# A change to a kernel

A Trainium2 kernel in Tile for eight cores. Each change is traced through the code before it is run; then its result is given, and at the end why.

## The reference

~~~python
import numpy as np
import jax
import jax.numpy as jnp
def _softmax(x, axis=-1):
    return jax.nn.softmax(x, axis=axis)
def _gelu(x):
    return jax.nn.gelu(x, approximate=True)
def _silu(x):
    return jax.nn.silu(x)
def _sigmoid(x):
    return jax.nn.sigmoid(x)
def _layernorm(x, axis=-1, eps=1e-5):
    m = jnp.mean(x, axis=axis, keepdims=True)
    v = jnp.var(x, axis=axis, keepdims=True)
    return (x - m) / jnp.sqrt(v + eps)
def _scatter_add(tgt, idx, src, axis=0):
    return tgt.at[idx].add(src)
def _segment_sum(src, seg, n):
    return jax.ops.segment_sum(src, seg, n)
kernel_name = 'mk_conv_preact_d1_conv_nhwc128_34a615'
def setup_float32(seed: int = 0):
    np.random.seed(seed)
    _w = jnp.asarray
    def _rec_inputs():
        import jax
        import jax.numpy as jnp
        _gk = jax.random.key(0)
        x = -1.904e-05 + 0.9999 * jax.random.normal(jax.random.fold_in(_gk, 1), (8, 200, 288, 128), jnp.float32)
        return x
    x = _rec_inputs()
    def _L0_conv_setup():
        import jax, jax.numpy as jnp
        import numpy as np
        B, N, L, D, K = (8, 200, 288, 128, 128)
        key = jax.random.key(0)
        ks = jax.random.split(key, 6)
        s = 1.0 / np.sqrt(D)
        return {'X': jax.random.normal(ks[0], (B, N, L, D), dtype=jnp.float32), 'pattern': jax.random.normal(ks[1], (K, D), dtype=jnp.float32), 'Wq': jax.random.normal(ks[2], (D, D), dtype=jnp.float32) * s, 'bq': jax.random.normal(ks[3], (D,), dtype=jnp.float32) * s, 'Wk': jax.random.normal(ks[4], (D, D), dtype=jnp.float32) * s, 'bk': jax.random.normal(ks[5], (D,), dtype=jnp.float32) * s}
    _L0_conv_all = _L0_conv_setup()
    _L0_conv_in = {k: v for k, v in _L0_conv_all.items() if k in ('pattern', 'Wq', 'bq', 'Wk', 'bk', )}
    del _L0_conv_all
    return {
        "x": x,
        "L0_conv_pattern": _L0_conv_in["pattern"],
        "L0_conv_Wq": _L0_conv_in["Wq"],
        "L0_conv_bq": _L0_conv_in["bq"],
        "L0_conv_Wk": _L0_conv_in["Wk"],
        "L0_conv_bk": _L0_conv_in["bk"],
    }
def reference_float32(x, L0_conv_pattern, L0_conv_Wq, L0_conv_bq, L0_conv_Wk, L0_conv_bk):
    import jax
    import jax.numpy as jnp
    def _L0_conv_ref(X, pattern, Wq, bq, Wk, bk):
        import jax, jax.numpy as jnp
        import numpy as np
        B, N, L, D, K = (8, 200, 288, 128, 128)
        pat_k = pattern @ Wk.T + bk
        qry = jnp.einsum('bnld,ed->bnle', X, Wq) + bq
        temperature = jnp.sqrt(jnp.asarray(D, dtype=X.dtype))
        weight = jnp.einsum('kd,bnld->bnlk', pat_k, qry) / temperature
        weight = jax.nn.softmax(weight, axis=3)
        w_X = jnp.einsum('bnlk,kd->bnld', weight, pattern)
        return w_X
    def _gn(v, G=32, eps=1e-5):
        B_, H_, W_, C_ = v.shape
        g = v.reshape(B_, H_, W_, G, C_ // G)
        m = jnp.mean(g, axis=(1, 2, 4), keepdims=True)
        s = jnp.var(g, axis=(1, 2, 4), keepdims=True)
        return ((g - m) / jnp.sqrt(s + eps)).reshape(v.shape)
    def _ln_c(v, eps=1e-6):
        m = jnp.mean(v, axis=-1, keepdims=True)
        s = jnp.var(v, axis=-1, keepdims=True)
        return (v - m) / jnp.sqrt(s + eps)
    def _ln_t(v, eps=1e-5):
        m = jnp.mean(v, axis=-1, keepdims=True)
        s = jnp.var(v, axis=-1, keepdims=True)
        return (v - m) / jnp.sqrt(s + eps)
    def _to_tokens(v):
        B_, H_, W_, C_ = v.shape
        return v.reshape(B_, H_ * W_, C_)
    def _from_tokens(t, like):
        return t.reshape(like.shape)
    x = x + _L0_conv_ref(_gn(x), L0_conv_pattern, L0_conv_Wq, L0_conv_bq, L0_conv_Wk, L0_conv_bk)
    return x
_drawn_inputs = setup_float32
def setup_float32(seed=0):
    import zlib
    import numpy as np
    out = dict(_drawn_inputs(seed))
    spreads = {}
    factors = {'L0_conv_bq': 4.64, 'L0_conv_bk': 8.0}
    for name, (base, spread) in spreads.items():
        noise = np.random.default_rng([zlib.crc32(name.encode()), seed]).standard_normal(out[name].shape)
        drawn = base * np.exp(spread * noise) if base else spread * noise
        out[name] = jnp.asarray(drawn.astype(out[name].dtype))
    for name, factor in factors.items():
        out[name] = (out[name] * factor).astype(out[name].dtype)
    return out
def setup_inputs():
    return {k: jnp.asarray(v).astype(jnp.bfloat16) for k, v in setup_float32(0).items()}
def reference(**inputs):
    out = reference_float32(**{k: v.astype(jnp.float32) for k, v in inputs.items()})
    return jax.tree.map(lambda v: v.astype(jnp.bfloat16), out)
~~~

## The kernel

This version passes the check below.

~~~python
import concourse.bass as bass
from concourse import mybir
from concourse.masks import make_identity
from concourse.libnrt import (
    PhysicalAddress,
    get_dma_mask_from_physical,
    logical_to_physical_core_id,
)
BF = mybir.dt.bfloat16
F32 = mybir.dt.float32
ACTF = mybir.ActivationFunctionType
ALU = mybir.AluOpType
AX = mybir.AxisListType
CORES = 8
ALL = [list(range(CORES))]
B, TOK, D, K = 8, 57600, 128, 128
LOC = TOK // CORES
NT = LOC // 128
LEFT = LOC - NT * 128
NG = 32
EPS = 1e-5
CH = [8] * 7
SYNC = mybir.DependencyInfo(mybir.DependencyClass.Sync, mybir.DependencyReason.DATA)
def input_shard_spec():
    return {}
def _route(arm, to_rank):
    rank = arm.logical % CORES
    dst = logical_to_physical_core_id(arm.logical - rank + to_rank, arm.node_id_4, trn_type="TRN2")
    pa = PhysicalAddress.from_phys(dst, node_id=arm.node_id_4)
    return dict(
        pid=pa.pnc,
        routing_id=pa.rid,
        dma_engine_mask=get_dma_mask_from_physical(arm.pa.phys, dst),
    )
def _lanes_into(arm, from_rank):
    rank = arm.logical % CORES
    src = logical_to_physical_core_id(arm.logical - rank + from_rank, arm.node_id_4, trn_type="TRN2")
    return bin(get_dma_mask_from_physical(src, arm.pa.phys)).count("1")
def kernel(tc, ins, outs):
    nc = tc.nc
    out = outs[0].rearrange("b h w d -> b (h w) d")
    xin = ins["x"].rearrange("b h w d -> b (h w) d")
    pid = nc.sync.partition_id()
    is0 = pid == 0
    not0 = pid != 0
    is1 = pid == 1
    lbase = nc.sync.snap(pid * LOC + NT * 128)
    base = nc.sync.snap(pid * LOC)
    from contextlib import ExitStack
    with ExitStack() as es:
        const = es.enter_context(tc.sbuf_pool(name="const", bufs=1))
        xpool = es.enter_context(tc.sbuf_pool(name="xpool", bufs=5))
        spool = es.enter_context(tc.sbuf_pool(name="spool", bufs=3))
        work = es.enter_context(tc.sbuf_pool(name="work", bufs=4))
        lpool = es.enter_context(tc.sbuf_pool(name="land", bufs=5))
        small = es.enter_context(tc.sbuf_pool(name="small", bufs=2))
        ps1 = es.enter_context(tc.psum_pool(name="ps1", bufs=1))
        ps2 = es.enter_context(tc.psum_pool(name="ps2", bufs=2))
        class InOrder:
            def __init__(self, engine):
                self.engine = engine
            def __getattr__(self, name):
                verb = getattr(self.engine, name)
                return lambda *args, **kwargs: tc.keep_in_program_order(verb(*args, **kwargs))
        PE, ACT, DVE = InOrder(nc.tensor), InOrder(nc.scalar), InOrder(nc.vector)
        misc = ps1.tile([128, 512], F32, name="misc")
        nmp_of = [misc[:, 64 * (i + 1) : 64 * (i + 2)].bitcast(BF) for i in range(2)]
        z_of = [misc[:, 8 * i : 8 * i + 4] for i in range(2)]
        gms = ps1.tile([128, 512], F32, name="gm")
        gm_of = [gms[:, 256 * i : 256 * i + 129] for i in range(2)]
        pr, px = misc[:, 256 : 256 + 2 * NG], misc[:, 384:386]
        x_tiles, stats, gathered, sums, mines = {}, {}, {}, {}, {}
        pushes = []
        def load(s, t0, t1, after=None):
            if t0 == 0:
                x_tiles[s] = xpool.tile([128, NT, D], BF, name="x")
            src = xin[s, bass.ds(base, NT * 128), :].rearrange("(p t) d -> p t d", p=128)
            for q in range(t0, t1, 14):
                t = slice(q, min(q + 14, t1))
                one = nc.sync.dma_start(out=x_tiles[s][:, t], in_=src[:, t])
                if after is not None:
                    tc.add_manual_dep(one.ins, after.ins.name, SYNC, reason="load order")
        def load_left(s):
            h, i = divmod(s, 4)
            nc.sync.dma_start(out=xl[32 * i : 32 * i + 32, h, :], in_=xin[s, bass.ds(lbase, LEFT), :])
        def load_piece(s, p):
            if p == 0:
                x_tiles[s] = xpool.tile([128, NT, D], BF, name="x")
            t = slice(8 * p, 8 * p + 8)
            src = xin[s, bass.ds(base, NT * 128), :].rearrange("(p t) d -> p t d", p=128)
            nc.sync.dma_start(out=x_tiles[s][:, t], in_=src[:, t], cond=not0)
            stage = spool.tile([128, 8, D], BF, name="stage")
            src0 = xin[s, 0 : NT * 128, :].rearrange("(p t) d -> p t d", p=128)
            nc.sync.dma_start(out=stage[:], in_=src0[:, t], cond=is1)
            pushes.append((x_tiles[s][:, t], stage))
        nc.scalar.preload_act_table_set("natural_log_exp_and_others")
        load(0, 0, NT)
        wq = const.tile([128, 128], BF, name="wq")
        wk = const.tile([128, 128], BF, name="wk")
        pat = const.tile([128, 128], BF, name="pat")
        bqb = const.tile([128, 1], BF, name="bqb")
        bkb = const.tile([128, 1], BF, name="bkb")
        nc.scalar.dma_start(out=wq[:], in_=ins["L0_conv_Wq"][:, :])
        nc.scalar.dma_start(out=wk[:], in_=ins["L0_conv_Wk"][:, :])
        nc.scalar.dma_start(out=pat[:], in_=ins["L0_conv_pattern"][:, :])
        nc.scalar.dma_start(out=bqb[:], in_=ins["L0_conv_bq"][:].rearrange("(d o) -> d o", o=1))
        nc.scalar.dma_start(out=bkb[:], in_=ins["L0_conv_bk"][:].rearrange("(d o) -> d o", o=1))
        xl = const.tile([128, 2, D], BF, name="xl")
        load_left(0)
        load_left(1)
        load(1, 0, 35)
        ones = const.tile([128, 128], BF, name="ones")
        DVE.memset(ones[:], 1.0)
        ident = const.tile([128, 128], BF, name="ident")
        make_identity(nc, ident[:])
        ident32 = const.tile([128, 128], F32, name="ident32")
        DVE.tensor_copy(out=ident32[:], in_=ident[:])
        one32 = const.tile([1, 1], F32, name="one32")
        DVE.memset(one32[:], 1.0)
        sel = const.tile([128, 4, 128], BF, name="sel")
        for i in range(4):
            DVE.tensor_copy(out=sel[:, i, :], in_=ident[:, i : i + 1].to_broadcast([128, 128]))
        gmat = const.tile([128, NG], F32, name="gmat")
        DVE.tensor_reduce(
            out=gmat[:], in_=ident32[:].rearrange("p (g c) -> p g c", c=4), axis=AX.X, op=ALU.add
        )
        DVE.tensor_scalar(gmat[:], gmat[:], 1.0 / (TOK * 4), None, op0=ALU.mult)
        nmx = []
        for i in range(3):
            t = const.tile([128, 128], BF, name=f"nmx{i}")
            DVE.memset(t[:], 0.0)
            nmx.append(t)
        def gram(s, t0, t1):
            x, gm = x_tiles[s], gm_of[s % 2]
            for j in range(t0, t1):
                PE.matmul(gm[:, 0:128], lhsT=x[:, j, :], rhs=x[:, j, :], start=j == 0, stop=False, skip_group_check=True)
                PE.matmul(gm[:, 128:129], lhsT=x[:, j, :], rhs=ones[:, 0:1], start=False, stop=False, skip_group_check=True)
        def sums_in(s):
            gm = gm_of[s % 2]
            h, i = divmod(s, 4)
            lx = xl[32 * i : 32 * i + 32, h, :]
            tp = dict(tile_position=(32 * i, 0))
            PE.matmul(gm[:, 0:128], lhsT=lx, rhs=lx, start=False, stop=True, skip_group_check=True, **tp)
            PE.matmul(
                gm[:, 128:129], lhsT=lx, rhs=ones[32 * i : 32 * i + 32, 0:1], start=False, stop=True, skip_group_check=True, **tp
            )
            v = small.tile([128, 2], F32, name="v")
            dg = small.tile([128, 128], F32, name="dg")
            DVE.tensor_copy(out=v[:, 0:1], in_=gm[:, 128:129])
            DVE.tensor_tensor(out=dg[:], in0=gm[:, 0:128], in1=ident32[:], op=ALU.mult)
            DVE.tensor_reduce(out=v[:, 1:2], in_=dg[:], axis=AX.X, op=ALU.add)
            sums[s] = v
        def sums_out(s):
            v = sums.pop(s)
            for c in range(2):
                PE.matmul(pr[0:1, c * NG : (c + 1) * NG], lhsT=v[:, c : c + 1], rhs=gmat[:], start=True, stop=True)
            mine = small.tile([1, 2 * NG], F32, name="mine")
            DVE.tensor_copy(out=mine[:], in_=pr[0:1, 0 : 2 * NG])
            mines[s] = mine
        def share(s):
            every = small.tile([1, CORES, 2 * NG], F32, name="every")
            with tc.collective(replica_groups=ALL, shared_outs=[every[:]], sems=1, stream="stats") as cc:
                inc = cc.remote_dma_broadcast_einops(
                    every[:], mines.pop(s)[:], remote_sem=cc.sems[0], repeat="R p f -> S p R f"
                )
                cc.wait_inc(cc.sems[0], inc, acquire=[every[:]])
                gathered[s] = every
                return cc.last_trigger
        def finish_stats(s):
            every = gathered.pop(s)
            tot = small.tile([1, 2, NG], F32, name="tot")
            msq = small.tile([1, NG], F32, name="msq")
            sb = small.tile([1, 2, NG], F32, name="sb")
            wide = small.tile([1, 2, NG, 4], F32, name="wide")
            st = const.tile([128, 2], F32, name=f"st{s}")
            DVE.tensor_reduce(
                out=tot[:], in_=every[:].rearrange("p r (c g) -> p c g r", c=2), axis=AX.X, op=ALU.add
            )
            DVE.tensor_tensor(out=msq[:], in0=tot[:, 0, :], in1=tot[:, 0, :], op=ALU.mult)
            DVE.tensor_tensor(out=msq[:], in0=tot[:, 1, :], in1=msq[:], op=ALU.subtract)
            DVE.tensor_scalar(msq[:], msq[:], 0.0, EPS, op0=ALU.max, op1=ALU.add)
            yield
            ACT.activation(out=msq[:], in_=msq[:], func=ACTF.Ln)
            ACT.activation(out=sb[:, 0, :], in_=msq[:], func=ACTF.Exp, scale=-0.5)
            yield
            DVE.scalar_tensor_tensor(
                out=sb[:, 1, :], in0=tot[:, 0, :], scalar=-1.0, in1=sb[:, 0, :], op0=ALU.mult, op1=ALU.mult
            )
            DVE.tensor_copy(out=wide[:], in_=sb[:].unsqueeze(3).to_broadcast([1, 2, NG, 4]))
            for c in range(2):
                PE.matmul(
                    px[:, c : c + 1], lhsT=wide[:, c].rearrange("p g c -> p (g c)"), rhs=one32[:], start=True, stop=True
                )
            yield
            DVE.tensor_copy(out=st[:], in_=px)
            stats[s] = st
        pcount = [0]
        def stage_transpose(g):
            n, x, sts = g["n"], g["x"], g["sts"]
            xT = ps1.tile([128, 4, 128], BF, name="xT")
            for i in range(n):
                PE.transpose(xT[:, i, :], x[:, g["j0"] + i, :], ident[:])
            g["xh"] = xh = work.tile([128, 4, 128], BF, name="xh")
            if len(sts) == 1:
                st = stats[sts[0]]
                ACT.activation(
                    out=xh[:, 0:n], in_=xT[:, 0:n], func=ACTF.Identity, bias=st[:, 1:2], scale=st[:, 0:1]
                )
                return
            for i in range(n):
                for q in range(4):
                    st = stats[sts[4 * i + q]]
                    c = slice(32 * q, 32 * q + 32)
                    ACT.activation(
                        out=xh[:, i, c], in_=xT[:, i, c], func=ACTF.Identity, bias=st[:, 1:2], scale=st[:, 0:1]
                    )
        def stage_max(g):
            n, xh = g["n"], g["xh"]
            L = ps2.tile([128, 4, 128], F32, name="L")
            PE.matmul(
                L[:, 0:n], lhsT=ones[:], rhs=c2[:, 0 : n * 128], start=True, stop=False, skip_group_check=True
            )
            for i in range(n):
                PE.matmul(
                    L[:, i], lhsT=xh[:, i], rhs=a0[:], start=False, stop=i == n - 1, skip_group_check=True
                )
            nm = nmx[g["idx"] % 3]
            DVE.tensor_reduce(out=nm[:, 0:n], in_=L[:, 0:n], axis=AX.X, op=ALU.max, negate=True)
        def stage_exp(g, filler):
            n, xh, nm = g["n"], g["xh"], nmx[g["idx"] % 3]
            nmp = nmp_of[g["idx"] % 2]
            PE.transpose(nmp, nm[:], ident[:])
            nmT = work.tile([128, 128], BF, name="nmT")
            ACT.copy(out=nmT[:], in_=nmp)
            LT = ps1.tile([128, 4, 128], F32, name="LT")
            PE.matmul(LT[:, 0:n], lhsT=a0[:], rhs=xh[:, 0:n], start=True, stop=False, skip_group_check=True)
            next(filler, None)
            for i in range(n):
                PE.matmul(
                    LT[:, i], lhsT=sel[:, i, :], rhs=nmT[:], start=False, stop=i == n - 1, skip_group_check=True
                )
            g["wT"] = wT = work.tile([128, 4, 128], BF, name="wT")
            ACT.activation(out=wT[:, 0:n], in_=LT[:, 0:n], func=ACTF.Exp, bias=c0[:, 0:1])
        def stage_out(g):
            n, wT, x, res = g["n"], g["wT"], g["x"], g["res"]
            O = ps2.tile([128, 4, 128], F32, name="O")
            Z = z_of[g["idx"] % 2]
            for i in range(n):
                PE.matmul(O[:, i], lhsT=wT[:, i], rhs=pat[:], start=True, stop=True)
                PE.matmul(Z[:, i : i + 1], lhsT=wT[:, i], rhs=ones[:, 0:1], start=True, stop=True)
            rz = work.tile([128, 4], F32, name="rz")
            DVE.reciprocal(out=rz[:, 0:n], in_=Z[:, 0:n])
            for i in range(n):
                DVE.scalar_tensor_tensor(
                    out=res[:, g["r0"] + i], in0=O[:, i], scalar=rz[:, i : i + 1], in1=x[:, g["j0"] + i],
                    op0=ALU.mult, op1=ALU.add,
                )
        def send(res, n, store, push=False):
            land = lpool.tile([128, CORES - 1, n, 128], BF, name="land")
            shared = [land[:]]
            if push:
                xn, stage = pushes.pop(0)
                shared.append(xn)
            stream = pcount[0] % 3
            pcount[0] += 1
            with tc.collective(
                replica_groups=ALL, shared_outs=shared, sems=1, stream=stream, alternate_barrier_sems=True,
            ) as cc:
                for arm in tc.SwitchCoreId([mybir.EngineType.Pool]):
                    rank = arm.logical % CORES
                    if rank == 0:
                        got = [land[:]]
                        cc.wait_entry_barrier(synchronizes=[land[:]])
                        total = sum(_lanes_into(arm, r) for r in range(1, CORES))
                        if push:
                            total += _lanes_into(arm, 1)
                            got.append(xn)
                        cc.wait_inc(cc.sems[0], total, acquire=got)
                    else:
                        cc.remote_dma(land[:, rank - 1], res[:, 0:n], remote_sem=cc.sems[0], **_route(arm, 0))
                        if rank == 1 and push:
                            cc.remote_dma(xn, stage[:], remote_sem=cc.sems[0], **_route(arm, 0))
            store(res, land)
        def store_main(s, t0, n):
            view = out[s].rearrange("(r m) d -> r m d", r=CORES)[:, 0 : NT * 128, :].rearrange("r (p t) d -> p r t d", p=128)
            def go(res, land):
                nc.sync.dma_start(out=view[:, 0, t0 : t0 + n, :], in_=res[:, 0:n], cond=is0, cond_hint=True)
                nc.sync.dma_start(out=view[:, 1:CORES, t0 : t0 + n, :], in_=land[:], cond=is0, cond_hint=True)
            return go
        def store_left(res, land):
            for h in range(2):
                for i in range(4):
                    view = out[4 * h + i].rearrange("(r m) d -> m r d", r=CORES)[NT * 128 : LOC]
                    p = slice(32 * i, 32 * i + 32)
                    nc.sync.dma_start(out=view[:, 0, :], in_=res[p, h, :], cond=is0, cond_hint=True)
                    nc.sync.dma_start(out=view[:, 1:CORES, :], in_=land[p, :, h, :], cond=is0, cond_hint=True)
        warm = ps2.tile([128, 4, 128], F32, name="L")
        for i in range(40):
            PE.matmul(warm[:, 0], lhsT=ones[:], rhs=ones[:], start=True, stop=True)
        gram(0, 0, NT)
        sums_in(0)
        sums_out(0)
        trigger = share(0)
        load(1, 35, NT, after=trigger)
        load(2, 0, NT, after=trigger)
        for s in range(2, B):
            load_left(s)
        wkT = const.tile([128, 128], F32, name="wkT")
        patT = const.tile([128, 128], F32, name="patT")
        wq32 = const.tile([128, 128], F32, name="wq32")
        pkT = const.tile([128, 128], F32, name="pkT")
        a0 = const.tile([128, 128], BF, name="a0")
        bq32 = const.tile([128, 128], F32, name="bq32")
        bk32 = const.tile([128, 1], F32, name="bk32")
        c0 = const.tile([128, 1], F32, name="c0")
        c2 = const.tile([128, 512], BF, name="c2")
        isq = 1.0 / float(D) ** 0.5
        DVE.tensor_copy(out=wq32[:], in_=wq[:])
        DVE.tensor_copy(out=bk32[:], in_=bkb[:])
        DVE.tensor_copy(out=bq32[:], in_=bqb[:, 0:1].to_broadcast([128, 128]))
        for src, dst in ((wk, wkT), (pat, patT)):
            tp = ps1.tile([128, 4, 128], BF, name="xT")
            PE.transpose(tp[:, 0, :], src[:], ident[:])
            DVE.tensor_copy(out=dst[:], in_=tp[:, 0, :])
        pk = ps2.tile([128, 4, 128], F32, name="L")
        PE.matmul(pk[:, 0, :], lhsT=wkT[:], rhs=patT[:], start=True, stop=True)
        DVE.tensor_scalar(pkT[:], pk[:, 0, :], bk32[:, 0:1], isq, op0=ALU.add, op1=ALU.mult)
        pa0 = ps2.tile([128, 4, 128], F32, name="L")
        PE.matmul(pa0[:, 0, :], lhsT=wq32[:], rhs=pkT[:], start=True, stop=True)
        DVE.tensor_copy(out=a0[:], in_=pa0[:, 0, :])
        pc0 = ps2.tile([128, 4, 128], F32, name="L")
        PE.matmul(pc0[:, 0, :], lhsT=pkT[:], rhs=bq32[:], start=True, stop=True)
        DVE.tensor_copy(out=c0[:], in_=pc0[:, 0, 0:1])
        gram(1, 0, 35)
        first = finish_stats(0)
        next(first)
        next(first)
        pc2 = ps2.tile([128, 4, 128], F32, name="L")
        PE.matmul(pc2[:, 0, :], lhsT=bq32[:], rhs=pkT[:], start=True, stop=True)
        chi = const.tile([128, 128], BF, name="chi")
        clo = const.tile([128, 128], F32, name="clo")
        crow = const.tile([128, 128], F32, name="crow")
        DVE.tensor_copy(out=chi[:], in_=pc2[:, 0, :])
        DVE.tensor_tensor(out=clo[:], in0=pc2[:, 0, :], in1=chi[:], op=ALU.subtract)
        DVE.tensor_scalar(clo[:], clo[:], ident32[:, 1:2], None, op0=ALU.mult)
        DVE.scalar_tensor_tensor(
            out=crow[:], in0=chi[:], scalar=ident32[:, 0:1], in1=clo[:], op0=ALU.mult, op1=ALU.add
        )
        DVE.tensor_copy(
            out=c2[:].rearrange("p (r k) -> p r k", r=4), in_=crow[:].unsqueeze(1).to_broadcast([128, 4, 128])
        )
        for _ in first:
            pass
        def fill():
            gram(1, 35, NT)
            sums_in(1)
            yield
            done = 1
            for s in range(2, B):
                of = 12 if s == 2 else 14
                for q in range(of):
                    if done is not None:
                        sums_out(done)
                        done = None
                    gram(s, NT * q // of, NT * (q + 1) // of)
                    if q == of - 1:
                        sums_in(s)
                        done = s
                    yield
            sums_out(done)
        def end():
            for s in range(1, B):
                for _ in range(10):
                    yield
                steps = finish_stats(s)
                for _ in range(4):
                    next(steps, None)
                    yield
        filler, ender = fill(), end()
        groups = []
        for s in range(B):
            t0 = 0
            sizes = CH if s else [4, 4] + CH[1:]
            if s == B - 1:
                sizes = CH[1:] + [4, 4]
            for k, n in enumerate(sizes):
                if s == B - 1 and k == 1:
                    groups.append(dict(x=None, j0=0, n=2, sts=list(range(B)), r0=0, send=dict(n=2, store=store_left)))
                for g in range(0, n, 4):
                    groups.append(dict(s=s, j0=t0 + g, n=min(4, n - g), sts=[s], r0=g))
                groups[-1]["send"] = dict(n=n, store=store_main(s, t0, n))
                t0 += n
        rides = [4 + 2 * p for p in range(35)]
        for i, g in enumerate(groups):
            g["idx"] = i
            if "send" in g and g.get("s") is not None:
                if rides and i + 3 >= rides[0]:
                    g["send"]["push"] = True
                    rides.pop(0)
        assert not rides
        def advance(stage, i):
            if not 0 <= i < len(groups):
                return
            g = groups[i]
            if stage == 0:
                if i % 2 == 0 and i // 2 < 35:
                    load_piece(3 + i // 14, i // 2 % 7)
                g["x"] = x_tiles[g["s"]] if "s" in g else xl
                stage_transpose(g)
            elif stage == 1:
                stage_max(g)
            elif stage == 2:
                stage_exp(g, iter(()) if i < 3 else filler)
            else:
                if g["r0"] == 0:
                    g["res"] = work.tile([128, 8, 128], BF, name="res")
                else:
                    g["res"] = groups[i - 1]["res"]
                stage_out(g)
                if "send" in g:
                    send(g["res"], **g["send"])
        for stage, i in ((0, 0), (1, 0), (0, 1), (2, 0), (1, 1), (3, 0), (0, 2), (2, 1), (1, 2), (3, 1), (0, 3), (2, 2)):
            advance(stage, i)
        for i in range(len(groups) + 3):
            if i > 3:
                advance(0, i)
            if i - 1 > 2:
                advance(1, i - 1)
            if i - 2 > 2:
                advance(2, i - 2)
            if i == 6 or i % 14 == 5 and i > 14 and i // 14 + 1 < B:
                share(1 if i == 6 else i // 14 + 1)
            if i - 3 > 1:
                advance(3, i - 3)
            next(ender, None)
~~~

## The check

Each version is built for the chip and then run in the instruction-level simulator with its race detector on. The run must end, and the outputs must be finite and agree with the reference within bounds. A version can fail by a data race, a semaphore race, a deadlock, NaN or inf, wrong values, a read of memory that it has not written, or a refusal by the build. The simulator fills memory that was never written with NaN and refuses most reads of bytes that still belong to an earlier tile. Tile gives a tile its slot at its first write; tiles of one tag take their slots in the order in which the code first writes them, while other ready work may be reordered; a deadlock over slots is found when the kernel is built.

## Change 1, to the kernel above

~~~diff
--- before.py
+++ after.py
@@ -16,10 +16,11 @@
 B, TOK, D, K = 8, 57600, 128, 128
 LOC = TOK // CORES
 NT = LOC // 128
-LEFT = LOC - NT * 128
+MAIN = CORES * NT * 128
 NG = 32
 EPS = 1e-5
 CH = [8] * 7
+NOSYNC = mybir.DependencyInfo(mybir.DependencyClass.NoSync, mybir.DependencyReason.DATA)
 SYNC = mybir.DependencyInfo(mybir.DependencyClass.Sync, mybir.DependencyReason.DATA)
 def input_shard_spec():
     return {}
@@ -32,6 +33,8 @@
         routing_id=pa.rid,
         dma_engine_mask=get_dma_mask_from_physical(arm.pa.phys, dst),
     )
+def _lanes_from(arm, to_rank):
+    return bin(_route(arm, to_rank)["dma_engine_mask"]).count("1")
 def _lanes_into(arm, from_rank):
     rank = arm.logical % CORES
     src = logical_to_physical_core_id(arm.logical - rank + from_rank, arm.node_id_4, trn_type="TRN2")
@@ -44,8 +47,7 @@
     is0 = pid == 0
     not0 = pid != 0
     is1 = pid == 1
-    lbase = nc.sync.snap(pid * LOC + NT * 128)
-    base = nc.sync.snap(pid * LOC)
+    base = nc.sync.snap(pid * (NT * 128))
     from contextlib import ExitStack
     with ExitStack() as es:
         const = es.enter_context(tc.sbuf_pool(name="const", bufs=1))
@@ -71,18 +73,15 @@
         pr, px = misc[:, 256 : 256 + 2 * NG], misc[:, 384:386]
         x_tiles, stats, gathered, sums, mines = {}, {}, {}, {}, {}
         pushes = []
-        def load(s, t0, t1, after=None):
+        def load(s, t0, t1, step, after=None):
             if t0 == 0:
                 x_tiles[s] = xpool.tile([128, NT, D], BF, name="x")
             src = xin[s, bass.ds(base, NT * 128), :].rearrange("(p t) d -> p t d", p=128)
-            for q in range(t0, t1, 14):
-                t = slice(q, min(q + 14, t1))
+            for q in range(t0, t1, step):
+                t = slice(q, min(q + step, t1))
                 one = nc.sync.dma_start(out=x_tiles[s][:, t], in_=src[:, t])
                 if after is not None:
                     tc.add_manual_dep(one.ins, after.ins.name, SYNC, reason="load order")
-        def load_left(s):
-            h, i = divmod(s, 4)
-            nc.sync.dma_start(out=xl[32 * i : 32 * i + 32, h, :], in_=xin[s, bass.ds(lbase, LEFT), :])
         def load_piece(s, p):
             if p == 0:
                 x_tiles[s] = xpool.tile([128, NT, D], BF, name="x")
@@ -94,126 +93,123 @@
             nc.sync.dma_start(out=stage[:], in_=src0[:, t], cond=is1)
             pushes.append((x_tiles[s][:, t], stage))
         nc.scalar.preload_act_table_set("natural_log_exp_and_others")
-        load(0, 0, NT)
+        load(0, 0, 48, 16)
+        load(0, 48, NT, 8)
         wq = const.tile([128, 128], BF, name="wq")
         wk = const.tile([128, 128], BF, name="wk")
         pat = const.tile([128, 128], BF, name="pat")
         bqb = const.tile([128, 1], BF, name="bqb")
         bkb = const.tile([128, 1], BF, name="bkb")
-        nc.scalar.dma_start(out=wq[:], in_=ins["L0_conv_Wq"][:, :])
         nc.scalar.dma_start(out=wk[:], in_=ins["L0_conv_Wk"][:, :])
         nc.scalar.dma_start(out=pat[:], in_=ins["L0_conv_pattern"][:, :])
+        nc.scalar.dma_start(out=wq[:], in_=ins["L0_conv_Wq"][:, :])
         nc.scalar.dma_start(out=bqb[:], in_=ins["L0_conv_bq"][:].rearrange("(d o) -> d o", o=1))
         nc.scalar.dma_start(out=bkb[:], in_=ins["L0_conv_bk"][:].rearrange("(d o) -> d o", o=1))
         xl = const.tile([128, 2, D], BF, name="xl")
-        load_left(0)
-        load_left(1)
-        load(1, 0, 35)
+        nc.sync.dma_start(
+            out=xl[:], in_=xin[bass.ds(pid, 1), MAIN:TOK, :].rearrange("s (p t) d -> p (s t) d", p=128)
+        )
+        load(1, 0, 35, 14)
         ones = const.tile([128, 128], BF, name="ones")
         DVE.memset(ones[:], 1.0)
         ident = const.tile([128, 128], BF, name="ident")
         make_identity(nc, ident[:])
         ident32 = const.tile([128, 128], F32, name="ident32")
         DVE.tensor_copy(out=ident32[:], in_=ident[:])
-        one32 = const.tile([1, 1], F32, name="one32")
-        DVE.memset(one32[:], 1.0)
-        sel = const.tile([128, 4, 128], BF, name="sel")
-        for i in range(4):
-            DVE.tensor_copy(out=sel[:, i, :], in_=ident[:, i : i + 1].to_broadcast([128, 128]))
+        signs = const.tile([CORES, 2], F32, name="signs")
+        DVE.memset(signs[:, 0:1], -1.0)
+        DVE.memset(signs[:, 1:2], 1.0)
+        eps = const.tile([128, 1], F32, name="eps")
+        DVE.memset(eps[:], EPS)
         gmat = const.tile([128, NG], F32, name="gmat")
         DVE.tensor_reduce(
             out=gmat[:], in_=ident32[:].rearrange("p (g c) -> p g c", c=4), axis=AX.X, op=ALU.add
         )
         DVE.tensor_scalar(gmat[:], gmat[:], 1.0 / (TOK * 4), None, op0=ALU.mult)
+        own = const.tile([128, B], F32, name="own")
+        DVE.memset(own[:], 0.0)
+        vpid = nc.vector.partition_id()
+        DVE.memset(own[:, bass.ds(vpid, 1)], 1.0)
+        stl = const.tile([128, 2], F32, name="stl")
+        DVE.memset(stl[:], 0.0)
+        sel = const.tile([128, 4, 128], BF, name="sel")
         nmx = []
         for i in range(3):
             t = const.tile([128, 128], BF, name=f"nmx{i}")
             DVE.memset(t[:], 0.0)
             nmx.append(t)
+        def square(gm, tile, start, stop):
+            PE.matmul(gm[:, 0:128], lhsT=tile, rhs=tile, start=start, stop=stop, skip_group_check=True)
+            PE.matmul(gm[:, 128:129], lhsT=tile, rhs=ones[:, 0:1], start=False, stop=stop, skip_group_check=True)
         def gram(s, t0, t1):
-            x, gm = x_tiles[s], gm_of[s % 2]
             for j in range(t0, t1):
-                PE.matmul(gm[:, 0:128], lhsT=x[:, j, :], rhs=x[:, j, :], start=j == 0, stop=False, skip_group_check=True)
-                PE.matmul(gm[:, 128:129], lhsT=x[:, j, :], rhs=ones[:, 0:1], start=False, stop=False, skip_group_check=True)
-        def sums_in(s):
-            gm = gm_of[s % 2]
-            h, i = divmod(s, 4)
-            lx = xl[32 * i : 32 * i + 32, h, :]
-            tp = dict(tile_position=(32 * i, 0))
-            PE.matmul(gm[:, 0:128], lhsT=lx, rhs=lx, start=False, stop=True, skip_group_check=True, **tp)
-            PE.matmul(
-                gm[:, 128:129], lhsT=lx, rhs=ones[32 * i : 32 * i + 32, 0:1], start=False, stop=True, skip_group_check=True, **tp
-            )
+                square(gm_of[s % 2], x_tiles[s][:, j, :], j == 0, j == NT - 1)
+        def sums_in(gm):
             v = small.tile([128, 2], F32, name="v")
             dg = small.tile([128, 128], F32, name="dg")
             DVE.tensor_copy(out=v[:, 0:1], in_=gm[:, 128:129])
             DVE.tensor_tensor(out=dg[:], in0=gm[:, 0:128], in1=ident32[:], op=ALU.mult)
             DVE.tensor_reduce(out=v[:, 1:2], in_=dg[:], axis=AX.X, op=ALU.add)
-            sums[s] = v
-        def sums_out(s):
-            v = sums.pop(s)
+            return v
+        def by_group(v):
             for c in range(2):
                 PE.matmul(pr[0:1, c * NG : (c + 1) * NG], lhsT=v[:, c : c + 1], rhs=gmat[:], start=True, stop=True)
-            mine = small.tile([1, 2 * NG], F32, name="mine")
-            DVE.tensor_copy(out=mine[:], in_=pr[0:1, 0 : 2 * NG])
+        def sums_out(s):
+            by_group(sums.pop(s))
+            mine = small.tile([1, 2 * D], F32, name="mine")
+            DVE.scalar_tensor_tensor(
+                out=mine[:].rearrange("p (g c) -> p g c", c=4),
+                in0=lmine[:].unsqueeze(2).to_broadcast([1, 2 * NG, 4]),
+                scalar=own[0:1, s : s + 1],
+                in1=pr[0:1, 0 : 2 * NG].unsqueeze(2).to_broadcast([1, 2 * NG, 4]),
+                op0=ALU.mult,
+                op1=ALU.add,
+            )
             mines[s] = mine
-        def share(s):
-            every = small.tile([1, CORES, 2 * NG], F32, name="every")
+        def share(s, behind=False):
+            every = small.tile([CORES, 2 * D], F32, name="every")
+            past = [i for i in nc.cur_bb.bb.instructions if i.engine == mybir.EngineType.Pool][-1]
             with tc.collective(replica_groups=ALL, shared_outs=[every[:]], sems=1, stream="stats") as cc:
+                if behind:
+                    tc.add_manual_dep(cc.barrier_signals[0], past.name, NOSYNC, reason="behind the sends")
                 inc = cc.remote_dma_broadcast_einops(
-                    every[:], mines.pop(s)[:], remote_sem=cc.sems[0], repeat="R p f -> S p R f"
+                    every[:], mines.pop(s)[:], remote_sem=cc.sems[0], repeat="R p f -> S (R p) f"
                 )
                 cc.wait_inc(cc.sems[0], inc, acquire=[every[:]])
                 gathered[s] = every
                 return cc.last_trigger
         def finish_stats(s):
             every = gathered.pop(s)
-            tot = small.tile([1, 2, NG], F32, name="tot")
-            msq = small.tile([1, NG], F32, name="msq")
-            sb = small.tile([1, 2, NG], F32, name="sb")
-            wide = small.tile([1, 2, NG, 4], F32, name="wide")
+            for c in range(2):
+                PE.matmul(px[:, c : c + 1], lhsT=every[:, c * D : (c + 1) * D], rhs=signs[:, c : c + 1], start=True, stop=True)
+            yield
             st = const.tile([128, 2], F32, name=f"st{s}")
-            DVE.tensor_reduce(
-                out=tot[:], in_=every[:].rearrange("p r (c g) -> p c g r", c=2), axis=AX.X, op=ALU.add
+            m = small.tile([128, 2], F32, name="m")
+            var = small.tile([128, 1], F32, name="var")
+            DVE.tensor_copy(out=m[:], in_=px)
+            DVE.scalar_tensor_tensor(
+                out=var[:], in0=m[:, 0:1], scalar=m[:, 0:1], in1=m[:, 1:2], op0=ALU.mult, op1=ALU.subtract
             )
-            DVE.tensor_tensor(out=msq[:], in0=tot[:, 0, :], in1=tot[:, 0, :], op=ALU.mult)
-            DVE.tensor_tensor(out=msq[:], in0=tot[:, 1, :], in1=msq[:], op=ALU.subtract)
-            DVE.tensor_scalar(msq[:], msq[:], 0.0, EPS, op0=ALU.max, op1=ALU.add)
-            yield
-            ACT.activation(out=msq[:], in_=msq[:], func=ACTF.Ln)
-            ACT.activation(out=sb[:, 0, :], in_=msq[:], func=ACTF.Exp, scale=-0.5)
+            DVE.tensor_scalar(var[:], var[:], -1.0, 0.0, op0=ALU.mult, op1=ALU.max)
+            ACT.activation(out=var[:], in_=var[:], func=ACTF.Ln, bias=eps[:, 0:1])
+            ACT.activation(out=st[:, 0:1], in_=var[:], func=ACTF.Exp, scale=-0.5)
+            ACT.activation(out=st[:, 1:2], in_=st[:, 0:1], func=ACTF.Identity, scale=m[:, 0:1])
+            stats[s] = st
             yield
             DVE.scalar_tensor_tensor(
-                out=sb[:, 1, :], in0=tot[:, 0, :], scalar=-1.0, in1=sb[:, 0, :], op0=ALU.mult, op1=ALU.mult
+                out=stl[:], in0=st[:], scalar=own[:, s : s + 1], in1=stl[:], op0=ALU.mult, op1=ALU.add
             )
-            DVE.tensor_copy(out=wide[:], in_=sb[:].unsqueeze(3).to_broadcast([1, 2, NG, 4]))
-            for c in range(2):
-                PE.matmul(
-                    px[:, c : c + 1], lhsT=wide[:, c].rearrange("p g c -> p (g c)"), rhs=one32[:], start=True, stop=True
-                )
-            yield
-            DVE.tensor_copy(out=st[:], in_=px)
-            stats[s] = st
         pcount = [0]
         def stage_transpose(g):
-            n, x, sts = g["n"], g["x"], g["sts"]
+            n, x = g["n"], g["x"]
             xT = ps1.tile([128, 4, 128], BF, name="xT")
             for i in range(n):
                 PE.transpose(xT[:, i, :], x[:, g["j0"] + i, :], ident[:])
+            g["xT"] = xT
+        def stage_norm(g):
+            n, xT, st = g["n"], g["xT"], g["st"]()
             g["xh"] = xh = work.tile([128, 4, 128], BF, name="xh")
-            if len(sts) == 1:
-                st = stats[sts[0]]
-                ACT.activation(
-                    out=xh[:, 0:n], in_=xT[:, 0:n], func=ACTF.Identity, bias=st[:, 1:2], scale=st[:, 0:1]
-                )
-                return
-            for i in range(n):
-                for q in range(4):
-                    st = stats[sts[4 * i + q]]
-                    c = slice(32 * q, 32 * q + 32)
-                    ACT.activation(
-                        out=xh[:, i, c], in_=xT[:, i, c], func=ACTF.Identity, bias=st[:, 1:2], scale=st[:, 0:1]
-                    )
+            ACT.activation(out=xh[:, 0:n], in_=xT[:, 0:n], func=ACTF.Identity, bias=st[:, 1:2], scale=st[:, 0:1])
         def stage_max(g):
             n, xh = g["n"], g["xh"]
             L = ps2.tile([128, 4, 128], F32, name="L")
@@ -226,7 +222,7 @@
                 )
             nm = nmx[g["idx"] % 3]
             DVE.tensor_reduce(out=nm[:, 0:n], in_=L[:, 0:n], axis=AX.X, op=ALU.max, negate=True)
-        def stage_exp(g, filler):
+        def stage_exp(g, work_between):
             n, xh, nm = g["n"], g["xh"], nmx[g["idx"] % 3]
             nmp = nmp_of[g["idx"] % 2]
             PE.transpose(nmp, nm[:], ident[:])
@@ -234,7 +230,7 @@
             ACT.copy(out=nmT[:], in_=nmp)
             LT = ps1.tile([128, 4, 128], F32, name="LT")
             PE.matmul(LT[:, 0:n], lhsT=a0[:], rhs=xh[:, 0:n], start=True, stop=False, skip_group_check=True)
-            next(filler, None)
+            work_between()
             for i in range(n):
                 PE.matmul(
                     LT[:, i], lhsT=sel[:, i, :], rhs=nmT[:], start=False, stop=i == n - 1, skip_group_check=True
@@ -255,7 +251,7 @@
                     out=res[:, g["r0"] + i], in0=O[:, i], scalar=rz[:, i : i + 1], in1=x[:, g["j0"] + i],
                     op0=ALU.mult, op1=ALU.add,
                 )
-        def send(res, n, store, push=False):
+        def send(res, n, store, push=False, last=False):
             land = lpool.tile([128, CORES - 1, n, 128], BF, name="land")
             shared = [land[:]]
             if push:
@@ -264,7 +260,7 @@
             stream = pcount[0] % 3
             pcount[0] += 1
             with tc.collective(
-                replica_groups=ALL, shared_outs=shared, sems=1, stream=stream, alternate_barrier_sems=True,
+                replica_groups=ALL, shared_outs=shared, sems=2, stream=stream, alternate_barrier_sems=True,
             ) as cc:
                 for arm in tc.SwitchCoreId([mybir.EngineType.Pool]):
                     rank = arm.logical % CORES
@@ -277,34 +273,29 @@
                             got.append(xn)
                         cc.wait_inc(cc.sems[0], total, acquire=got)
                     else:
-                        cc.remote_dma(land[:, rank - 1], res[:, 0:n], remote_sem=cc.sems[0], **_route(arm, 0))
+                        arrive, sent = cc.sems
+                        lanes, read = _lanes_from(arm, 0), [res[:, 0:n]]
+                        cc.remote_dma(land[:, rank - 1], res[:, 0:n], remote_sem=arrive, local_sem=sent, **_route(arm, 0))
                         if rank == 1 and push:
-                            cc.remote_dma(xn, stage[:], remote_sem=cc.sems[0], **_route(arm, 0))
+                            cc.remote_dma(xn, stage[:], remote_sem=arrive, local_sem=sent, **_route(arm, 0))
+                            lanes, read = 2 * lanes, [*read, stage[:]]
+                        cc.wait_inc(sent, lanes, acquire_for_writing=read, block_collective=last)
             store(res, land)
         def store_main(s, t0, n):
-            view = out[s].rearrange("(r m) d -> r m d", r=CORES)[:, 0 : NT * 128, :].rearrange("r (p t) d -> p r t d", p=128)
+            view = out[s, 0:MAIN, :].rearrange("(r p t) d -> p r t d", r=CORES, p=128)
             def go(res, land):
                 nc.sync.dma_start(out=view[:, 0, t0 : t0 + n, :], in_=res[:, 0:n], cond=is0, cond_hint=True)
                 nc.sync.dma_start(out=view[:, 1:CORES, t0 : t0 + n, :], in_=land[:], cond=is0, cond_hint=True)
             return go
         def store_left(res, land):
-            for h in range(2):
-                for i in range(4):
-                    view = out[4 * h + i].rearrange("(r m) d -> m r d", r=CORES)[NT * 128 : LOC]
-                    p = slice(32 * i, 32 * i + 32)
-                    nc.sync.dma_start(out=view[:, 0, :], in_=res[p, h, :], cond=is0, cond_hint=True)
-                    nc.sync.dma_start(out=view[:, 1:CORES, :], in_=land[p, :, h, :], cond=is0, cond_hint=True)
-        warm = ps2.tile([128, 4, 128], F32, name="L")
-        for i in range(40):
-            PE.matmul(warm[:, 0], lhsT=ones[:], rhs=ones[:], start=True, stop=True)
-        gram(0, 0, NT)
-        sums_in(0)
-        sums_out(0)
-        trigger = share(0)
-        load(1, 35, NT, after=trigger)
-        load(2, 0, NT, after=trigger)
-        for s in range(2, B):
-            load_left(s)
+            tail = out[:, MAIN:TOK, :].rearrange("s (p t) d -> p s t d", p=128)
+            nc.sync.dma_start(out=tail[:, 0], in_=res[:, 0:2], cond=is0, cond_hint=True)
+            nc.sync.dma_start(out=tail[:, 1:CORES], in_=land[:], cond=is0, cond_hint=True)
+        def warm(n):
+            t = ps2.tile([128, 4, 128], F32, name="O")
+            for i in range(n):
+                PE.matmul(t[:, 0], lhsT=ones[:], rhs=ones[:], start=True, stop=True)
+        warm(40)
         wkT = const.tile([128, 128], F32, name="wkT")
         patT = const.tile([128, 128], F32, name="patT")
         wq32 = const.tile([128, 128], F32, name="wq32")
@@ -315,26 +306,24 @@
         c0 = const.tile([128, 1], F32, name="c0")
         c2 = const.tile([128, 512], BF, name="c2")
         isq = 1.0 / float(D) ** 0.5
-        DVE.tensor_copy(out=wq32[:], in_=wq[:])
-        DVE.tensor_copy(out=bk32[:], in_=bkb[:])
-        DVE.tensor_copy(out=bq32[:], in_=bqb[:, 0:1].to_broadcast([128, 128]))
         for src, dst in ((wk, wkT), (pat, patT)):
             tp = ps1.tile([128, 4, 128], BF, name="xT")
             PE.transpose(tp[:, 0, :], src[:], ident[:])
             DVE.tensor_copy(out=dst[:], in_=tp[:, 0, :])
+        DVE.tensor_copy(out=wq32[:], in_=wq[:])
+        DVE.tensor_copy(out=bk32[:], in_=bkb[:])
+        DVE.tensor_copy(out=bq32[:], in_=bqb[:, 0:1].to_broadcast([128, 128]))
+        warm(4)
         pk = ps2.tile([128, 4, 128], F32, name="L")
         PE.matmul(pk[:, 0, :], lhsT=wkT[:], rhs=patT[:], start=True, stop=True)
         DVE.tensor_scalar(pkT[:], pk[:, 0, :], bk32[:, 0:1], isq, op0=ALU.add, op1=ALU.mult)
+        gram(0, 0, 8)
         pa0 = ps2.tile([128, 4, 128], F32, name="L")
         PE.matmul(pa0[:, 0, :], lhsT=wq32[:], rhs=pkT[:], start=True, stop=True)
         DVE.tensor_copy(out=a0[:], in_=pa0[:, 0, :])
         pc0 = ps2.tile([128, 4, 128], F32, name="L")
         PE.matmul(pc0[:, 0, :], lhsT=pkT[:], rhs=bq32[:], start=True, stop=True)
         DVE.tensor_copy(out=c0[:], in_=pc0[:, 0, 0:1])
-        gram(1, 0, 35)
-        first = finish_stats(0)
-        next(first)
-        next(first)
         pc2 = ps2.tile([128, 4, 128], F32, name="L")
         PE.matmul(pc2[:, 0, :], lhsT=bq32[:], rhs=pkT[:], start=True, stop=True)
         chi = const.tile([128, 128], BF, name="chi")
@@ -349,13 +338,51 @@
         DVE.tensor_copy(
             out=c2[:].rearrange("p (r k) -> p r k", r=4), in_=crow[:].unsqueeze(1).to_broadcast([128, 4, 128])
         )
-        for _ in first:
-            pass
+        gram(0, 8, 32)
+        for t in range(2):
+            square(gm_of[1], xl[:, t, :], t == 0, t == 1)
+        gram(0, 32, 40)
+        by_group(sums_in(gm_of[1]))
+        lmine = const.tile([1, 2 * NG], F32, name="lmine")
+        DVE.tensor_copy(out=lmine[:], in_=pr[0:1, 0 : 2 * NG])
+        for i in range(4):
+            DVE.tensor_copy(out=sel[:, i, :], in_=ident[:, i : i + 1].to_broadcast([128, 128]))
+        gram(0, 40, NT)
+        sums[0] = sums_in(gm_of[0])
+        sums_out(0)
+        trigger = share(0)
+        load(1, 35, NT, 11, after=trigger)
+        load(2, 0, NT, 14, after=trigger)
+        groups = []
+        first = []
+        for s in range(B):
+            t0 = 0
+            first.append(len(groups))
+            sizes = [8] * 7
+            if s == 0:
+                sizes = [2, 2, 4, 4, 4] + [8] * 5
+            if s == B - 1:
+                sizes = [8] * 6 + [4, 4]
+            for k, n in enumerate(sizes):
+                if s == B - 1 and k == 1:
+                    groups.append(dict(x=xl, st=lambda: stl, j0=0, n=2, r0=0, send=dict(n=2, store=store_left)))
+                for g in range(0, n, 4):
+                    groups.append(dict(s=s, st=lambda s=s: stats[s], j0=t0 + g, n=min(4, n - g), r0=g))
+                groups[-1]["send"] = dict(n=n, store=store_main(s, t0, n))
+                t0 += n
+        rides = [6 + 2 * p for p in range(35)]
+        for i, g in enumerate(groups):
+            g["idx"] = i
+            if "send" in g:
+                g["send"]["last"] = i >= len(groups) - 17
+                if "s" in g and rides and i + 3 >= rides[0]:
+                    g["send"]["push"] = True
+                    rides.pop(0)
+        assert not rides
         def fill():
-            gram(1, 35, NT)
-            sums_in(1)
             yield
-            done = 1
+            yield
+            done = None
             for s in range(2, B):
                 of = 12 if s == 2 else 14
                 for q in range(of):
@@ -364,53 +391,23 @@
                         done = None
                     gram(s, NT * q // of, NT * (q + 1) // of)
                     if q == of - 1:
-                        sums_in(s)
+                        sums[s] = sums_in(gm_of[s % 2])
                         done = s
                     yield
             sums_out(done)
-        def end():
-            for s in range(1, B):
-                for _ in range(10):
-                    yield
-                steps = finish_stats(s)
-                for _ in range(4):
-                    next(steps, None)
-                    yield
-        filler, ender = fill(), end()
-        groups = []
-        for s in range(B):
-            t0 = 0
-            sizes = CH if s else [4, 4] + CH[1:]
-            if s == B - 1:
-                sizes = CH[1:] + [4, 4]
-            for k, n in enumerate(sizes):
-                if s == B - 1 and k == 1:
-                    groups.append(dict(x=None, j0=0, n=2, sts=list(range(B)), r0=0, send=dict(n=2, store=store_left)))
-                for g in range(0, n, 4):
-                    groups.append(dict(s=s, j0=t0 + g, n=min(4, n - g), sts=[s], r0=g))
-                groups[-1]["send"] = dict(n=n, store=store_main(s, t0, n))
-                t0 += n
-        rides = [4 + 2 * p for p in range(35)]
-        for i, g in enumerate(groups):
-            g["idx"] = i
-            if "send" in g and g.get("s") is not None:
-                if rides and i + 3 >= rides[0]:
-                    g["send"]["push"] = True
-                    rides.pop(0)
-        assert not rides
-        def advance(stage, i):
+        filler = fill()
+        def advance(stage, i, work_between=lambda: next(filler, None)):
             if not 0 <= i < len(groups):
                 return
             g = groups[i]
             if stage == 0:
-                if i % 2 == 0 and i // 2 < 35:
-                    load_piece(3 + i // 14, i // 2 % 7)
-                g["x"] = x_tiles[g["s"]] if "s" in g else xl
+                if "s" in g:
+                    g["x"] = x_tiles[g["s"]]
                 stage_transpose(g)
             elif stage == 1:
                 stage_max(g)
             elif stage == 2:
-                stage_exp(g, iter(()) if i < 3 else filler)
+                stage_exp(g, work_between)
             else:
                 if g["r0"] == 0:
                     g["res"] = work.tile([128, 8, 128], BF, name="res")
@@ -419,17 +416,53 @@
                 stage_out(g)
                 if "send" in g:
                     send(g["res"], **g["send"])
-        for stage, i in ((0, 0), (1, 0), (0, 1), (2, 0), (1, 1), (3, 0), (0, 2), (2, 1), (1, 2), (3, 1), (0, 3), (2, 2)):
-            advance(stage, i)
-        for i in range(len(groups) + 3):
-            if i > 3:
-                advance(0, i)
-            if i - 1 > 2:
-                advance(1, i - 1)
-            if i - 2 > 2:
-                advance(2, i - 2)
-            if i == 6 or i % 14 == 5 and i > 14 and i // 14 + 1 < B:
-                share(1 if i == 6 else i // 14 + 1)
-            if i - 3 > 1:
+        def norm(i):
+            if 0 <= i < len(groups):
+                stage_norm(groups[i])
+        advance(0, 0)
+        gram(1, 0, 12)
+        steps = finish_stats(0)
+        next(steps)
+        next(steps)
+        norm(0)
+        gram(1, 12, 28)
+        advance(1, 0)
+        advance(0, 1)
+        norm(1)
+        gram(1, 28, 35)
+        advance(2, 0, lambda: gram(1, 35, 40))
+        advance(1, 1)
+        advance(0, 2)
+        norm(2)
+        gram(1, 40, 45)
+        advance(3, 0)
+        advance(2, 1, lambda: gram(1, 45, 50))
+        advance(1, 2)
+        advance(0, 3)
+        norm(3)
+        gram(1, 50, NT)
+        sums[1] = sums_in(gm_of[1])
+        advance(3, 1)
+        for _ in steps:
+            pass
+        for i in range(4, len(groups) + 3):
+            if i % 2 == 0 and i - 4 < 70:
+                load_piece(3 + (i - 4) // 14, (i - 4) // 2 % 7)
+            advance(0, i)
+            norm(i)
+            advance(1, i - 1)
+            advance(2, i - 2)
+            if i == 4:
+                sums_out(1)
+            if i > 4:
                 advance(3, i - 3)
-            next(ender, None)
+            if i == 6:
+                share(1, behind=True)
+            for s in range(2, B):
+                if i == first[s] - 10:
+                    share(s, behind=True)
+            for s in range(1, B):
+                if i == first[s] - 5:
+                    steps = finish_stats(s)
+                if first[s] - 5 <= i <= first[s] - 3:
+                    next(steps, None)
~~~

### Trace

**Step 1. Hunks in order.**
- Constants: `MAIN = 8*56*128 = 57344` replaces `LEFT`; `NOSYNC` and `_lanes_from` are new.
- `base` becomes `pid * 7168`; `load` takes a step; `load_left` is removed.
- `xl` now holds the last 256 tokens of sample `pid`.
- `signs`, `eps`, `own` and `stl` are new const tiles; `one32` is removed; `sel` is filled later.
- `square` replaces the gram body, and `sums_in` takes a PSUM view.
- `sums_out`, `share` and `finish_stats` work on `[8, 256]` channel sums.
- `stage_norm` is split from `stage_transpose`.
- `send` has two semaphores and a local wait; stores use new views.
- The prologue is reordered: gram(0) is cut into pieces, with the tail's `square` on `gm_of[1]` between them.
- Group sizes, rides and the main loop are new.

**Step 2. Token split.** Eight cores take 7168 tokens each of `[0, 57344)`, and 57600 - 57344 = 256 = 128*2 remain per sample. `xl[:]` is `[128, 2, 128]`, and its source with s = 1, p = 128, t = 2 has that shape. `store_left` writes rank r's two rows per partition to sample r through `tail[:, 0]` and `tail[:, 1:CORES]`, of shape `[128, 7, 2, 128]` like `land`. `store_main` has `(r p t)` with t = 56, matching `base`. The token mapping is consistent.

**Step 3. Statistics arithmetic.** `signs` gives m[:,0] = -mean and m[:,1] = E[x²]. `var` = mean² - E[x²], then times -1 and max 0. Ln takes bias `eps`; Exp with -0.5 gives rstd; Identity with scale m[:,0] gives -mean*rstd. `mine` repeats each group value over c = 4, so column c*128 + d holds channel d. `every` has partitions 0–7, and both matmul operands span the same eight. The formula is right if the incoming sums are.

**Step 4. `sums_out` operands.** `in0` is `lmine` in SBUF and `in1` is `pr` in PSUM, so VectorE has only one PSUM tensor input. `own[0:1, s]` is 1 only where pid equals s, so the tail sums are added once across the cores. `lmine` is written by `DVE.tensor_copy(out=lmine[:], ...)` before `sums_out(0)`. No operand here is read before its writer.

**Step 5. Gram accumulation in the prologue.** `gms` is `[128, 512]` F32, 2048 bytes per partition, exactly one bank. `gm_of[0]` is columns 0–128 and `gm_of[1]` is columns 256–384, so both lie in that bank.

The old order was gram(0, 0, 56) complete, `sums_in(0)`, then gram(1) starting. No second start fell inside an open group.

The new order, in issue order on PE, is:
- `gram(0, 0, 8)`: j = 0 has start=True. The column-128 matmul uses start=False, so it relies on that start having cleared bits outside its own columns.
- `gram(0, 8, 32)`: all start=False, accumulating tiles 8 to 31.
- `for t in range(2): square(gm_of[1], xl[:, t, :], t == 0, t == 1)`: at t = 0, start=True on columns 256–383, output on 128 partitions.
- `gram(0, 32, 40)`, then `gram(0, 40, NT)`: all start=False.

Question: does the start at t = 0 touch group 0? The Trainium skill's PSUM page states that a first matmul clears the written bits of the whole 2 KiB bank over every quadrant it writes, leaving data alone, and that a later matmul without the flag overwrites wherever the bit is clear. M = 128 covers all four quadrants. So the bits of columns 0–128 are cleared with tiles 0–31 of sample 0 still only partly summed.

At j = 32, `start=j == 0` is False and the bits are clear, so `gm[:, 0:128]` is overwritten with tile 32 alone, and `gm[:, 128:129]` likewise. From j = 33 to 55 the sums accumulate. Result: 24 of 56 tiles; 32 are lost.

**Step 6. Could something rescue those sums?** PE is `InOrder`, so the square cannot slide before j = 0 or after j = 55. `skip_group_check=True` silences the group check. `sums[0] = sums_in(gm_of[0])` is read once, after `gram(0, 40, NT)`; no earlier copy exists. The same loss occurs on all eight cores. The tail group itself is intact: its second matmul has start=False and no other start intervenes before it is read.

**Step 7. Size of the effect.** `gmat` still divides by `TOK * 4`. E[x²] for sample 0 is about 24/56 = 0.43, plus a tail share of 256/57600. Variance near 0.43 instead of 1 gives rstd near 1.52. Every normalised value of sample 0 is scaled by about 1.5, so the softmax logits stretch and the weights sharpen over all 57600 tokens of sample 0. The values remain finite. The logits are not tiny, so the shift in `w_X` is a plain fraction of its size, well over bf16 rounding.

**Step 8. Other samples.** gram(1) starts at `gram(1, 0, 12)` after `sums_in(gm_of[0])`. It runs 12, 28, 35, 40, 45, 50, 56 with no other gm start between. The filler's first two trips yield; gram(2) starts at loop i = 6 after `sums[1]` is read. Later samples run strictly one after another, so only sample 0 suffers.

**Step 9. Schedule indices.** `first` = 0, 15, 29, 43, 57, 71, 85, 99. The filler ends gram(2) at i = 17, runs `sums_out(2)` at 18, and `share(2)` runs at 19. For s = 7, gram covers i = 74–87, `sums_out` is at 88 and share at 89. `sums_out(1)` at i = 4 precedes `share(1)` at 6. Three `next` calls at first[s]-5 to first[s]-3 exhaust `finish_stats`, so `stats[s]` exists before `norm(first[s])`, and `stl` is complete before the left group. The dictionaries hold their entries when read.

**Step 10. Pushes and slots.** Piece 0 loads at i = 4 and rides group 3 at i = 6; piece 6 rides group 16 at i = 19, while gram(3) spans i = 18–31. x[5] takes x[0]'s slot at i = 32, after group 14's last use at i = 17. PSUM has misc, gm, xT, LT plus two each of L and O: eight banks. None of this stalls.

**Step 11. `send` local wait.** `sent` counts `_lanes_from(arm, 0)`, doubled where rank 1 pushes, matching the one or two DMAs that carry `local_sem=sent`. Arrivals at rank 0 still use `cc.sems[0]`. The builder's treatment of `block_collective` and `barrier_signals` is not printed; no fault shows in the lines given.

**Step 12. Weighing.** The bit clearing in step 5 is certain on every schedule and raises no error. The outputs should be finite with sample 0 off, caught by the comparison with the reference. The remaining doubt is whether the bounds are loose enough to admit one altered sample, plus unseen builder behaviour in the collectives.

Verdict before the run: it gives wrong values (chance of passing: 7 in 100).

### Result

The version gave wrong values.

~~~text
AssertionError: relative error 4.158829e-02 > 2e-2
assert 0.04158829306957933 < 0.02
~~~

## Trying a fix

Step 5 found it: the relative error 0.0416 against the bound 0.02 is the message's whole content, and it fits sample 0's sums losing 32 of 56 tiles to the start at t = 0. That start must go; `gram(0, 0, 8)` already cleared the shared bank's bits.

~~~diff
--- before.py
+++ after.py
@@ -341,5 +341,5 @@
         gram(0, 8, 32)
         for t in range(2):
-            square(gm_of[1], xl[:, t, :], t == 0, t == 1)
+            square(gm_of[1], xl[:, t, :], False, t == 1)
         gram(0, 32, 40)
         by_group(sums_in(gm_of[1]))
~~~

The start at j = 0 of sample 0 clears all of `gms`'s bits, and PE order puts it before the tail. At t = 0 columns 256 to 384 are therefore clear and get overwritten; t = 1 adds. Group 0 keeps its bits and sums 56 tiles. `gram(1, 0, 12)` later starts afresh. No tile or semaphore changes. The remaining risk is a smaller numeric fault that the 0.0416 hid. Chance of passing: 93 in 100.

The patched version passed the check.

The run confirms that dropping the one start is enough; it says nothing of a chip, on which the patched version was not run. The patch cures the fault and keeps the tail's matmuls between the pieces of `gram(0, ...)`. It now leans on j = 0 of `gram(0, 0, 8)` coming first in `gms`. Placing the tail's group after `gram(0, 40, NT)` with its start kept would also do, but would give up the interleaving.

## Why change 1 failed

The rule comes from the PSUM page of the Trainium skill: a matmul with the start flag clears the written bits, not the data, over its whole 2 KiB bank on each quadrant it writes. Before the change every second start in `gms` came after the other sample's last matmul. A trn2 chip would lose the same tiles without an error, as the page describes.

The trace in hindsight. The forecast before the first run was right, and by the real cause. Step 5 decided it, and step 6 closed the escape through reordering or an earlier copy. The recount agrees: 24576/57600 plus 256/57600 gives 0.431, rstd about 1.52; samples' groups start at 0, 15, 29, 43, 57, 71, 85, 99. Step 12's doubt about the bounds is settled: one altered sample of eight exceeds them. Step 11 left the builder's behaviour open. Where `last` is False, the wait itself holds no engine: this core's later writes of the buffers named in `acquire_for_writing=`, here `res` and on a pushing rank 1 also `stage`, wait for the count. Where `last` is True, it also runs as a Pool wait that holds this collective's later sends, signals and waits. The patched version passed with those lines unchanged.

To carry over. When a new accumulation group is placed between the matmuls of another, check whether both outputs share a PSUM bank and quadrant. If they do, a start flag on the second makes the first overwrite its partial sum at its next matmul.
